# A change to a kernel

A Trainium2 kernel in raw Bass. Each change is traced through the code before it is run; then its result is given, and at the end why.

## The kernel

This version passes the check below. Parts that the changes do not touch are left out, as marked.

~~~python
from contextlib import ExitStack
import math
import numpy as np
import concourse.bass as bass
from concourse import mybir
from concourse.alu_op_type import AluOpType as ALU
ACT = mybir.ActivationFunctionType
AX = mybir.AxisListType
F32, F16, BF16 = mybir.dt.float32, mybir.dt.float16, mybir.dt.bfloat16
I32, U32 = mybir.dt.int32, mybir.dt.uint32
P = 128
B, T, D = 8, 512, 256
N_TOK = B * T
N_TILES = N_TOK // P
QT = T // P
C = D // P
# ... lines 17 to 19 left out
GROUPS = len(GROUP_TILES) * HEADS
EPS = 1e-5
# ... lines 22 to 27 left out
W1_SCALE = 64.0
# ... lines 29 to 31 left out
SLOTS = N_TOK // P + E - 1
# ... lines 33 to 37 left out
H1 = 704
FP4_BLOCK = 16
# ... lines 40 to 50 left out
    def __init__(self, per):
        self.per, self.n, self.trip = per, 0, None
    def add(self, k=1):
# ... lines 54 to 62 left out
def wait(eng, sem, value):
    if isinstance(value, int) and value <= 0:
        return
    eng.wait_ge(sem, value)
def layernorm_stats(block, stats, s_bn, n_bn, s_st, s_sd):
    mv, sd = stats["mv"], stats["sd"]
    @block.vector
    def _(dve):
        for t in range(N_TILES):
            if n_bn:
                wait(dve, s_bn, n_bn - N_TILES + t + 1)
            dve.bn_aggr(mv[:, t, :], stats["bn"][:, t, :]).then_inc(s_st, 1)
        dve.wait_ge(s_st, N_TILES)
        dve.tensor_scalar(sd[:, :], mv[:, :, 1], EPS, None, ALU.add).then_inc(s_st, 1)
        dve.wait_ge(s_sd, 1)
        dve.reciprocal(stats["rstd"][:, :], sd[:, :]).then_inc(s_sd, 1)
    @block.scalar
# ... lines 80 to 86 stand in the diff
    if L1:
        AT_1 = (1, 2, 4, 6, 8, 12, 14, 15, 16, 18, 19, 21)
        AT_XT = (19, 20, 22, 23)
        AT_0 = (24, 26, 28, 30, 33, 34, 36, 38, 39, 40, 42, 43)
        AT_PROJ, YT_LAG = (55, 56, 57, 58), 1
    else:
        AT_1, AT_XT, AT_0 = (4, 8, 11, 14), (20, 22, 25, 26), (29, 32, 35, 38)
        AT_PROJ, YT_LAG = (57, 58, 60, 61), 3
# ... lines 95 to 102 left out
    PIECES = 12 if L1 else 4
    S, PT, W, ob = banks[0:2], banks[2:4], banks[5:7], (banks[4], banks[7])
    LOW = F16 if L1 else BF16
    ident_f, ident_b, ident_h, mask = consts["ident_f"], consts["ident_b"], consts["ident_h"], consts["mask"]
# ... lines 107 to 135 left out
    s_max = sem("max_ready")
# ... lines 137 to 140 left out
    s_pv = sem("pv_ready")
    s_oev = None if L1 else sem("head_out_taken")
    s_st = sem("stack_filled")
# ... lines 144 to 147 left out
    s_xn = sem("xn_ready")
# ... lines 149 to 152 left out
    s_y = sem("y_ready")
# ... lines 154 to 159 left out
    s_one = None if L1 else sem("one_ready")
    s_xs = sem("xn_step")
# ... lines 162 to 167 stand in the diff
        h, r = divmod(k, 3)
        if 0 <= k < GROUPS and r < FILLS:
            out += [("stack", 0, h + 1, r)] if h + 1 < HEADS else [("stack", 1, 0, r) for _ in nxt]
        out += [("piece", 0, 1, p) for p, at in enumerate(AT_1) if at == k]
        for _ in nxt:
            out += [("xT", 1, j) for j, at in enumerate(AT_XT) if at == k]
# ... lines 174 to 178 left out
    TAIL = AT_PROJ[-1] + 1 + LAG_WV
    FILLS_W = FILLS * HEADS + 2 * PIECES + QT + CHUNKS + QT
    assert FILLS_W % 2 == 0
    class Banks:
        def __init__(self):
            self.bank = 0
            self.t = Tally(FILLS_W - FILLS * HEADS)
# ... lines 186 to 194 left out
    def run(eng, prologue, slot, tallies, next_batch=lambda: None, besides=None):
# ... lines 196 to 265 left out
        taken = [None, None]
# ... lines 267 to 425 left out
                           scale=stats["rstd"][:, tile:tile + 1]).then_inc(s_xs, 1)
# ... lines 427 to 456 left out
        run(act, prologue, slot, [work_banks.t], besides=aside and aside[0])
    @block.sync
    def _(sp):
        for n in range(B * HEADS):
            sp.wait_ge(s_stev, n + 1)
            for a in range(2):
                sp.dma_start(stack[64 - 64 * a:128 - 64 * a, n % 2, 2 * T:3 * T],
                             stack[64 * a:64 * a + 64, n % 2, T:2 * T]).then_inc(s_swap[n % 2], 16)
    @block.vector
    def _(dve):
# ... lines 467 to 507 left out
        def take(kind, b, *a):
            bank, n = work_banks.next(kind)
            if kind == "piece":
# ... lines 511 to 527 left out
                else:
                    dve.wait_ge(s_ph, m + 1)
                    dve.tensor_tensor(rest[:, p % 2, :, :], W[bank][:, 0:384].rearrange("p (h d) -> p h d", d=DH0),
                                      parts[:, p % 2, :, 0, :], ALU.subtract).then_inc(s_taken, 1)
            elif kind == "yT":
                c, = a
                wait(dve, s_yTh, b * CHUNKS + c + 1)
                dve.tensor_tensor(yT[:, 1, c, :], W[bank][:, :], yT[:, 0, c, :], ALU.subtract).then_inc(s_yT, 1)
            elif kind == "proj":
# ... lines 537 to 540 left out
                    wait(dve, s_dve, tile + 1)
                x_tile = x_sb[:, bass.ds(tile, 1), :].rearrange("p o d -> p (o d)")
# ... lines 543 to 550 stand in the diff
            dve.tensor_tensor(xn_part[:, j % 2, 1, :], xn[:, j % 2, :], xn_part[:, j % 2, 0, :],
                              ALU.subtract).then_inc(s_xn, 1)
# ... lines 553 to 562 left out
        def rope_sum(p):
            wait(dve, s_w, p + 1)
            wait(dve, s_u, p + 1)
            wait(dve, s_piece, p - 1)
            dve.tensor_tensor(rope_z[:, p % 2, :, :], rope_u[:, p % 2, :, :], rope_w[:, :, :], ALU.add).then_inc(s_z, 1)
# ... lines 568 to 573 stand in the diff
                elif part == "M" and k < GROUPS:
                    row_max(b, k // 3, k % 3)
                elif part == "N" and k + 1 in AT_XT and not last:
                    normalize(b + 1, AT_XT.index(k + 1))
                elif part == "L" and 0 <= k - LAG_LO < GROUPS:
# ... lines 579 to 582 left out
        run(dve, prologue, slot, [work_banks.t], besides=aside and aside[1])
# ... lines 584 to 696 left out
        run(pool, prologue, slot, [chain], besides=aside and aside[2])
def attention0(block, d, x_sb, x_view, stats, consts, w, zeros, raw, xs, sem, sb, banks, lags, at):
    LAG_M, LAG_S = lags
    LAG_WA, LAG_WV = 0, 1
    AT_1, AT_V, AT_XT, AT_0, AT_PV, AT_OUT, AT_OT, AT_YT, AT_PROJ = at
# ... lines 702 to 704 left out
    PIECES = 4
# ... lines 706 to 711 left out
    S, ST, MT, W, ob = banks[0:2], banks[2:4], banks[4], banks[5:7], banks[7]
    ident_f, ident_b, mask = consts["ident_f"], consts["ident_b"], consts["mask"]
# ... lines 714 to 730 left out
    s_max = sem("max_ready")
# ... lines 732 to 736 left out
    s_pv = sem("quad_pv_ready")
    s_oT = sem("quad_outT_taken")
    s_st = sem("stack_filled")
# ... lines 740 to 743 left out
    s_xn = sem("xn_ready")
# ... lines 745 to 747 left out
    s_y = sem("quad_y_ready")
# ... lines 749 to 771 left out
    bn, mv, sd, rstd = (stats[k] for k in ("bn", "mv", "sd", "rstd"))
# ... lines 773 to 779 left out
        for n, (b0, b1) in enumerate(X_GROUPS):
# ... lines 781 to 802 left out
        for _ in nxt:
# ... lines 804 to 810 left out
    TAIL = AT_PROJ[-1] + 1 + LAG_WV
# ... lines 812 to 814 left out
        def __init__(self):
            self.bank = 0
            self.t = Tally(FILLS_W - HEADS)
# ... lines 818 to 822 left out
    def run(eng, prologue, slot, tallies, next_batch=lambda: None):
# ... lines 824 to 886 left out
        taken = [None, None]
# ... lines 888 to 1040 left out
        def roots(n, t0, t1):
            act.wait_ge(s_var, t1 + n + 1)
            act.activation(sd[:, t0:t1], sd[:, t0:t1], ACT.Sqrt).then_inc(s_root, 1)
# ... lines 1044 to 1157 left out
                dve.bn_stats(stats["bn"][:, bass.ds(tile, 1), :].rearrange("p o d -> p (o d)"),
                             x_sb[:, bass.ds(tile, 1), :].rearrange("p o d -> p (o d)"))
# ... lines 1160 to 1163 left out
                              stats["mv"][:, bass.ds(tile, 1), 0], stats["rstd"][:, bass.ds(tile, 1)],
# ... lines 1165 to 1322 left out
class L1Weights:
    def __init__(self, nc, scope, sem, w_raw):
        self.sb = lambda name, shape, dt: scope.enter_context(nc.sbuf_tensor(name + "_sb", shape, dt, side="right"))
        self.ring = w_raw
        self.w_raw = w_raw[:, :, :].rearrange("p r n -> p (r n)").rearrange("p (c n) -> p c n", c=C)
        self.w_out = self.sb("w_out1", [P, 2, HEADS * DH1 // P, D], F16)
        self.bias = self.sb("bias1", [P, 3 * HEADS * DH1], F32)
        self.bias_out = self.sb("bias_out1", [P, D], F32)
        self.cos = self.sb("cos", [P, 2, QT, DH1], F32)
        self.sin = self.sb("sin", [P, 2, QT, DH1], F32)
        self.s_load = sem("l1_weights_loaded")
        self.s_raw = sem("l1_in_weights_loaded")
        self.loads = 0
# ... lines 1336 to 1339 left out
    def load_rest(self, sp, d, part):
# ... lines 1341 to 1345 left out
        if part > 1:
            t = part - 2
            rest = [(dst[:, t, :, :], src[t].rearrange("(j p) n -> p j n", p=P))
                    for dst, src in ((self.cos, d["cos"]), (self.sin, d["sin"]))]
# ... lines 1350 to 1356 stand in the diff
    bn, mv, sd, rstd = (stats[k] for k in ("bn", "mv", "sd", "rstd"))
    s_scaled = sem("l1_value_bias_scaled")
    s_hi = sem("l1_weights_high_ready")
    s_out = sem("l1_out_weights_loaded")
    w_out = l1.w_out
    w_out_raw = raw_scope.enter_context(nc.sbuf_tensor("w_out_raw1_sb", [P, HEADS * DH1 // P, D], F32))
    s_sum = [sem(f"results_added{b}") for b in range(B)]
    s_bn = sem("row_stats_taken1")
    s_var = sem("row_variances1")
    s_sd = sem("row_roots1")
    neg = stats["neg"]
    def add_results(pool, t):
        pool.indirect_dma_start(x_sb[:, t, :], None, ys[:, :], bass.IndirectOffsetOnAxis(ap=pos[:, t:t + 1], axis=0),
                                compute_op=ALU.add).then_inc(s_sum[t // QT], 16)
    def partial_stats(dve, b):
        dve.wait_ge(s_sum[b], 16 * QT)
        for t in range(b * QT, (b + 1) * QT):
            dve.bn_stats(bn[:, t, :], x_sb[:, t, :]).then_inc(s_bn, 1)
    def variances(dve, group):
        n, t0, t1 = group
# ... lines 1377 to 1381 left out
    def roots(act, group):
        n, t0, t1 = group
        act.wait_ge(s_var, t1 + n + 1)
        act.activation(sd[:, t0:t1], sd[:, t0:t1], ACT.Sqrt).then_inc(s_sd, 1)
    def invert(dve, group):
        n, t0, t1 = group
# ... lines 1388 to 1395 left out
        def _(dve):
            for c in range(C):
                dve.wait_ge(s_hi, c + 1)
                dve.scalar_tensor_tensor(out=w_in[:, 1, c, :], in0=w_raw[:, c, :], scalar=W1_SCALE,
                                         in1=w_in[:, 0, c, :], op0=ALU.mult, op1=ALU.subtract)
            dve.wait_ge(s_hi, C + 1)
            dve.scalar_tensor_tensor(out=w_out[:, 1, :, :], in0=w_out_raw[:, :, :], scalar=W1_SCALE,
                                     in1=w_out[:, 0, :, :], op0=ALU.mult, op1=ALU.subtract)
            partial_stats(dve, 0)
            variances(dve, GROUP_A)
            invert(dve, GROUP_A)
        @block.sync
        def _(sp):
            sp.dma_start(w_out_raw[:, :, :], d["w_out1"].rearrange("(c p) n -> p c n", p=P)).then_inc(s_out, 16)
            sp.wait_ge(l1.s_load, 16 * l1.loads)
        @block.gpsimd
        def _(pool):
            for t in range(QT):
                add_results(pool, t)
            pool.wait_ge(l1.s_load, 16 * l1.loads)
            v = bias[:, 2 * HEADS * DH1:]
            pool.tensor_scalar(v, v, V_SCALE, 1.0, ALU.mult, ALU.mult).then_inc(s_scaled, 1)
        @block.scalar
        def _(act):
            act.wait_ge(l1.s_raw, 16 * L1_PARTS)
            for c in range(C):
                act.activation(w_in[:, 0, c, :], w_raw[:, c, :], ACT.Copy, scale=W1_SCALE).then_inc(s_hi, 1)
            act.wait_ge(s_out, 16)
            act.activation(w_out[:, 0, :, :], w_out_raw[:, :, :], ACT.Copy, scale=W1_SCALE).then_inc(s_hi, 1)
            roots(act, GROUP_A)
    raw_scope.close()
    AT_B = 0
    def act_aside(act, k):
# ... lines 1429 to 1432 left out
    def dve_aside(dve, k):
# ... lines 1434 to 1442 left out
        if k == GROUPS - 1:
            invert(dve, GROUP_C)
    def pool_aside(pool, k):
        if AT_B <= k < AT_B + QT:
# ... lines 1447 to 1456 stand in the diff
        for m, bank in ((0, "L0_ffn_gate_bank"), (1, "L0_ffn_up_bank")):
            sp.dma_start(raw[:, :, m, :], d[bank][e].rearrange("(c p) n -> p c n", p=P)).then_inc(s_raw[e % RAW_RING], 16)
# ... lines 1459 to 1461 left out
def moe(nc, d, x_sb, stats, consts, pos, xs, raw, l1_scope, sem, tensors, s_ln):
    ys = nc.dram_tensor("sorted_results", (SLOTS * P, D), F32).ap()
    gu_store = nc.dram_tensor("quantized_gate_up", (P, 2 * C * 2 * H1), F16).ap()
    dn_store = nc.dram_tensor("quantized_down", (P, H1_TILES * D), F32).ap()
    ident_f, ident_h = consts["ident_f"], consts["ident_h"]
    with ExitStack() as scope:
        sb = tensors(scope)
        w_gu = sb("w_gu", [P, 2, E, C, 2 * H0], F16)
        w_dn = sb("w_dn", [P, 2, E, H0 // P, D], F16)
# ... lines 1471 to 1480 left out
        banks = [scope.enter_context(nc.psum_tensor(f"moe_bank{i}", [P, 512], F32)) for i in range(8)]
# ... lines 1482 to 1487 left out
def moe_route(nc, d, x_sb, stats, ident_f, sem, sb, s_ln, xs, raw, w_gu, w_dn, pos, places, gather, routes, tile_expert, banks):
    H_RING = 3
    SIZES = (4, 6, 6, 6, 6, 4)
    FIRST = [sum(SIZES[:g]) for g in range(len(SIZES))]
    LAST = [a + n - 1 for a, n in zip(FIRST, SIZES)]
# ... lines 1493 to 1507 left out
    rows = sb("rows", [P, N_TILES, 2 * D], F16)
# ... lines 1509 to 1519 left out
    s_h = sem("h_ready")
# ... lines 1521 to 1542 left out
    after = range(ALONG, E * W_PIECES)
# ... lines 1544 to 1546 left out
        def _(sp):
            sp.dma_start(gate[:, :, :], d["gate_wT"].rearrange("(c p) e -> p c e", p=P)).then_inc(s_gate, 16)
            for dst, src in ((tri[:, :], d["tri"]), (ones[:, :], d["ones"]), (rank[:, :], d["rank"]), (tile_no[:, :, :], d["tile_no"]),
                             (row_no[:, :], d["row_no"]), (upto[:, :, :], d["upto"]), (begins[:, :], d["begins"]),
                             (expert_at[:, :], d["expert_at"])):
                sp.dma_start(dst, src).then_inc(s_small, 16)
            for e in range(RAW_RING, E):
                sp.wait_ge(s_wlo, (e - RAW_RING) * W_PIECES + 2)
                load_expert(sp, d, w_raw, s_raw, e, (False,))
                sp.wait_ge(s_wlo, (e - RAW_RING) * W_PIECES + 3)
                load_expert(sp, d, w_raw, s_raw, e, (True,))
            sp.wait_ge(s_small, 128)
# ... lines 1559 to 1566 left out
            def step(ins):
                nonlocal n
                ins.then_inc(s_d, 1)
                n += 1
                dve.wait_ge(s_d, n)
# ... lines 1572 to 1709 left out
        def _(pool):
            for g, k in enumerate(SIZES):
                pool.wait_ge(s_pos, g + 1)
                for t in range(FIRST[g], FIRST[g] + k):
                    pool.wait_ge(s_rows, t + 1)
                    pool.indirect_dma_start(xs[:, :], bass.IndirectOffsetOnAxis(ap=pos[:, t:t + 1], axis=0),
                                            rows[:, t, :], None).then_inc(s_scat, 16)
            pool.wait_ge(s_scat, 16 * N_TILES)
            pool.wait_ge(s_pos, len(SIZES) + 1)
            for t in range(2):
                gather(pool, t)
def moe_experts(nc, d, l1, ident_f, ident_h, gu_store, dn_store, sem, sb, xs, ys, w_gu, w_dn, pos, x_in, s_in, gather, routes, tile_expert,
# ... lines 1722 to 1724 left out
    silu = sb("silu", [P, 2, H0], F32)
# ... lines 1726 to 1729 left out
    s_xt = sem("rows_transposed")
    s_xT = sem("xT_moe_ready")
    s_gu = sem("gate_up_ready")
    s_silu = sem("silu_ready")
# ... lines 1734 to 1736 left out
    s_ht = sem("hidden_transposed")
    s_hT = sem("hidT_ready")
    s_y = sem("down_ready")
    s_yc = sem("y_moe_ready")
    s_out = [sem("y_stored_even"), sem("y_stored_odd")]
    XT, HT, GATE, UP, Y = banks[0], banks[1], banks[2:4], banks[4:6], banks[6:8]
    stage = sb("quantized_stage", [P, 2, 2 * C * P], F16)
    scale = sb("w_scale", [P, H1_TILES * D // FP4_BLOCK], F32)
    inv = sb("w_inv", [P, H1_TILES * D // FP4_BLOCK], F32)
    flat = l1.ring[:, :, :].rearrange("p r n -> p (r n)")
    RAW = H1_TILES * D
    raw, quot, magic = (flat[:, k * RAW:(k + 1) * RAW] for k in range(3))
# ... lines 1749 to 1772 left out
    def run(eng, step):
        for s in range(-1, SLOTS + 3):
            step(s, s % 2, s // 2)
    def on(t):
        return 0 <= t < SLOTS
    with nc.Block() as block:
        @block.sync
        def _(sp):
            def step(s, r, half):
                t = s - 3
                if on(t):
                    wait(sp, s_yc, t + 1)
                    sp.dma_start(ys[bass.ds(t * P, P), :], y[:, 1 - r, :]).then_inc(s_out[1 - r], 16)
# ... lines 1786 to 1924 left out
        def _(pool):
            for t in range(2, SLOTS):
                wait(pool, s_xt, t - 1)
                gather(pool, t)
        @block.vector
        def _(dve):
# ... lines 1931 to 1935 left out
            def quantize(m, g):
# ... lines 1937 to 1951 left out
                elif g == 5:
                    group = [lambda: dve.tensor_tensor(q, q, e, ALU.subtract)]
                else:
                    group = [lambda: dve.tensor_tensor(blocks_of(src), blocks_of(q), per_block(sc), ALU.mult)]
# ... lines 1956 to 1970 left out
            def step(s, r, half):
# ... lines 1972 to 1988 left out
                if m and m[0] < 2:
                    wait(dve, s_wh, m[0] + 1)
                    dve.tensor_tensor(w_part[:, 1, :], raw, w_part[:, 0, :], ALU.subtract).then_inc(s_wl, 1)
                if on(s):
                    wait(dve, s_silu, s + 1)
# ... lines 1994 to 1998 left out
def blocks_of(a):
    return a.rearrange("p (b k) -> p b k", k=FP4_BLOCK)
def per_block(a, rows=P):
    return a.unsqueeze(2).to_broadcast([rows, a.shape[1], FP4_BLOCK])
def fp4_quotients(dve, src, scale, inv, xn, e):
    return [
        lambda: dve.tensor_reduce(scale, blocks_of(src), AX.X, ALU.max, apply_absolute_value=True),
        lambda: dve.tensor_scalar(scale, scale, 1.0 / 6.0, 1e-12, ALU.mult, ALU.max),
        lambda: dve.reciprocal(inv, scale),
        lambda: dve.scalar_tensor_tensor(out=blocks_of(xn), in0=blocks_of(src), scalar=1.0 - 2.0 ** -24,
                                         in1=per_block(inv), op0=ALU.mult, op1=ALU.mult),
        lambda: dve.tensor_scalar(e.bitcast(I32), xn.bitcast(I32), 0x7F800000, None, ALU.bitwise_and),
# ... lines 2011 to 2243 stand in the diff
            return ctx.enter_context(nc.semaphore(name))
        def tensors(scope):
            return lambda name, shape, dt: scope.enter_context(nc.sbuf_tensor(name + "_sb", shape, dt))
        sb = tensors(ctx)
        x_sb = sb("x_sb", [P, N_TILES, D], F32)
        consts = {k: sb(k, [P, P], dt) for k, dt in
                  (("ident_f", F32), ("ident_b", BF16), ("ident_h", F16), ("mask", BF16))}
        stats = {"bn": sb("bn", [P, N_TILES, 6], F32), "mv": sb("mv", [P, N_TILES, 2], F32),
                 "sd": sb("sd", [P, N_TILES], F32), "rstd": sb("rstd", [P, N_TILES], F32), "neg": sb("neg", [P, N_TILES], F32)}
        x_view = d["L0_attn_x"].rearrange("b (t p) d -> p (b t) d", p=P)
        out_view = out.rearrange("b (t p) d -> p (b t) d", p=P)
        xs = nc.dram_tensor("sorted_rows", (SORTED, 2 * D), F16).ap()
        pos = sb("pos", [P, N_TILES], I32)
        s_ln = [(sem(f"ln_stats{n}"), sem(f"ln_root{n}")) for n in range(2)]
        raw_scope = ctx.enter_context(ExitStack())
        raw = {"ring": tensors(raw_scope)("w_raw", [P, RAW_RING, GU_LEN + DN_LEN], F32),
               "loaded": [sem(f"expert_loaded{r}") for r in range(RAW_RING)]}
        with ExitStack() as scope:
            psb = tensors(scope)
            banks = [scope.enter_context(nc.psum_tensor(f"a0_bank{i}", [P, 512], F32)) for i in range(8)]
# ... lines 2264 to 2271 left out
            al_k = psb("al_k", [P, QT, HEADS, 6], BF16)
            with nc.Block() as block:
                attention0(block, d, x_sb, x_view, stats, consts,
                           {"in": w_in, "out": w_out, "in_raw": w_raw, "out_raw": w_out_raw, "lora_a": lora_a, "lora_b": lora_b,
                            "alibi_q": al_q, "alibi_k": al_k},
# ... lines 2277 to 2285 stand in the diff
        v = v.astype(np.float32)
        hi = v.astype(bf)
        r = v - hi.astype(np.float32)
        mid = r.astype(bf)
        return [hi, mid, (r - mid.astype(np.float32)).astype(bf)]
# ... lines 2291 to 2301 left out
    pos = np.arange(T, dtype=np.float32)
# ... lines 2303 to 2339 left out
~~~

## The check

Each version is built for the chip and then run in the instruction-level simulator with its race detector on. The run must end, and the outputs must be finite and agree with the reference within bounds. A version can fail by a data race, a semaphore race, a deadlock, NaN or inf, wrong values, a read of memory that it has not written, or a refusal by the build. The simulator fills memory that was never written with NaN and refuses most reads of bytes that still belong to an earlier tile.

## Change 1, to the kernel above

~~~diff
--- before.py
+++ after.py
@@ -80,7 +80,7 @@
     def _(act):
         act.wait_ge(s_st, N_TILES + 1)
         act.activation(sd[:, :], sd[:, :], ACT.Sqrt).then_inc(s_sd, 1)
-def attention(block, layer, x_sb, stats, consts, w, sem, sb, banks, aside=None):
+def attention(block, layer, x_sb, stats, consts, w, sem, sb, banks, aside=None, behind=None):
     LAG_T, LAG_HI, LAG_LO, LAG_PV, LAG_WA, LAG_WV = LAGS[layer]
     LAG_OUT = LAG_PV + 3
     L1 = layer == 1
@@ -162,6 +162,7 @@
     s_u = sem("rope_cos_ready")
     s_z = sem("rope_ready")
     s_w = sem("rope_sin_ready")
+    after = behind and behind(s_pv)
     def work(k, last):
         out = []
         nxt = [] if last else [1]
@@ -543,8 +544,10 @@
                 dve.scalar_tensor_tensor(out=x_tile, in0=W[bank][:, 0:D], scalar=1.0 / (W1_SCALE * V_SCALE), in1=x_tile,
                                          op0=ALU.mult, op1=ALU.add).then_inc(s_proj, 1)
                 wait(dve, s_proj, tile + 1)
-                dve.bn_stats(stats["bn"][:, bass.ds(tile, 1), :].rearrange("p o d -> p (o d)"),
-                             x_sb[:, bass.ds(tile, 1), :].rearrange("p o d -> p (o d)"))
+                taken = dve.bn_stats(stats["bn"][:, bass.ds(tile, 1), :].rearrange("p o d -> p (o d)"),
+                                     x_sb[:, bass.ds(tile, 1), :].rearrange("p o d -> p (o d)"))
+                if b == B - 1:
+                    taken.then_inc(after.s_st, 1)
         def normalize(b, j):
             tile = b * QT + j
             wait(dve, s_xs, tile * 2 + 2)
@@ -568,6 +571,8 @@
         def slot(cur, off, k, last):
             b = cur + off
             h, r = divmod(k - LAG_OUT, 3)
+            if b == B - 1 and k == AT_PROJ[0] + LAG_WV:
+                after.head(dve)
             for part in DVE_ORDER[layer]:
                 if part == "O" and r == 0 and 0 <= h < HEADS:
                     take_out(b, h)
@@ -1350,7 +1355,7 @@
         for dst, src in rest:
             sp.dma_start(dst, src).then_inc(self.s_load, 16)
         self.loads += len(rest)
-def l1_attention(nc, d, x_sb, stats, consts, pos, ys, l1, raw_scope, sem, psb, scope):
+def l1_attention(nc, d, x_sb, stats, consts, pos, ys, l1, raw_scope, sem, psb, scope, ffn):
     banks = [scope.enter_context(nc.psum_tensor(f"a1_bank{i}", [P, 512], F32)) for i in range(8)]
     w_in = l1.sb("w_in1", [P, 2, C, 3 * HEADS * DH1], F16)
     w_raw, bias = l1.w_raw, l1.bias
@@ -1447,10 +1452,16 @@
             add_results(pool, QT + k - AT_B)
         if 20 <= k < 20 + N_TILES - 2 * QT:
             add_results(pool, 2 * QT + k - 20)
+    made = []
+    def behind(s_pv):
+        scope.close()
+        made.append(ffn(s_pv))
+        return made[0]
     with nc.Block() as block:
         attention(block, 1, x_sb, stats, consts,
                   {"in": w_in, "out": w_out, "bias": bias, "bias_out": l1.bias_out, "root_ready": s_sd, "cos": l1.cos, "sin": l1.sin},
-                  lambda n: sem(n + "_a1"), psb, banks, (act_aside, dve_aside, pool_aside))
+                  lambda n: sem(n + "_a1"), psb, banks, (act_aside, dve_aside, pool_aside), behind=behind)
+        made[0].program(block)
 def load_expert(sp, d, w_raw, s_raw, e, down=(False, True)):
     raw = w_raw[:, e % RAW_RING, 0:GU_LEN].rearrange("p (c m n) -> p c m n", c=C, m=2)
     if False in down:
@@ -2011,233 +2022,269 @@
         lambda: dve.tensor_scalar(e, e, 1.0, MAGIC, ALU.max, ALU.mult),
     ]
 GRID_SHIFT = 2.0 ** 22
-def fp4_ffn(nc, gu_store, dn_store, x_sb, stats, consts, sem, tensors, s_ln, out_view):
+class Fp4Ffn:
+    def __init__(self, *args):
+        self.head, self.program, self.s_st = fp4_ffn(*args)
+def fp4_ffn(nc, gu_store, dn_store, x_sb, stats, consts, sem, sb, scope, s_ln, s_pv, out_view):
     ident_f = consts["ident_f"]
     RT, LAST, PIECES = H1_TILES, H1_LAST, H1_PIECES
     NP = len(PIECES)
-    with ExitStack() as scope:
-        sb = tensors(scope)
-        w_gu = sb("w_gu1", [P, 2, C, 2 * H1], F16)
-        w_dn = sb("w_dn1", [P, RT, D], F32)
-        neg_mean = sb("neg_mean", [P, N_TILES], F32)
-        gu_bank = [scope.enter_context(nc.psum_tensor(f"gu_bank{j}", [P, 512], F32)) for j in range(NP)]
-        xt_bank = scope.enter_context(nc.psum_tensor("xt_bank", [P, 512], F32))
-        ht_bank = scope.enter_context(nc.psum_tensor("ht_bank", [P, 1024], F32))
-        y_bank = [scope.enter_context(nc.psum_tensor(f"y_bank{j}", [P, 512], F32)) for j in range(2)]
-        s_gu_in, s_dn_in = sem("gate_up_weights_loaded"), sem("down_weights_loaded")
-        with nc.Block() as block:
-            layernorm_stats(block, stats, None, 0, *s_ln)
-            @block.sync
-            def _(sp):
-                for a in range(2):
-                    sp.dma_start(w_gu[:, a, :, :], gu_store.rearrange("p (a c n) -> p a c n", a=2, c=C)[:, a, :, :]).then_inc(s_gu_in, 16)
-                full = (RT - 1) * D
-                sp.dma_start(w_dn[:, 0:RT - 1, :].rearrange("p k n -> p (k n)"), dn_store[:, 0:full]).then_inc(s_dn_in, 16)
-                sp.dma_start(w_dn[0:LAST, RT - 1, :], dn_store[0:LAST, full:]).then_inc(s_dn_in, 16)
-            @block.vector
-            def _(dve):
-                dve.wait_ge(s_ln[1], 2)
-                dve.scalar_tensor_tensor(out=neg_mean[:, :], in0=stats["mv"][:, :, 0], scalar=-1.0, in1=stats["rstd"][:, :],
-                                         op0=ALU.mult, op1=ALU.mult)
-        sb = tensors(scope)
-        V = H1 + D
-        NB = V // FP4_BLOCK
-        AHEAD = 4
-        pair = sb("pair", [P, 2, V], F32)
-        quot = sb("pair_quot", [P, 2, V], F32)
-        magic = sb("pair_magic", [P, 2, V], F32)
-        scale = sb("pair_scale", [P, 2, NB], F32)
-        inv = sb("pair_inv", [P, 2, NB], F32)
-        dq = sb("pair_q", [P, 2, V], F32)
-        xqT = sb("x_qT", [P, 2, 2, C, P], F16)
-        silu = sb("silu1", [P, 2, H1], F32)
-        hqT = sb("h_qT", [P, 2, RT * P], F32)
-        s_xn = sem("x_norm_ready")
-        s_max = sem("pair_max_ready")
-        s_scale = sem("pair_scale_ready")
-        s_inv = sem("pair_inv_ready")
-        s_quot = sem("pair_quotients_ready")
-        s_magic = sem("pair_magic_ready")
-        s_near = sem("pair_difference_ready")
-        s_round = sem("pair_rounded")
-        s_dq = sem("pair_quantized")
-        s_xt = sem("x_q_transposed")
-        s_xh = sem("x_qT_high_ready")
-        s_xl = sem("x_qT_low_ready")
-        s_gu = sem("gate_up_piece_ready")
-        s_silu = sem("silu_piece_ready")
-        s_h = sem("h_piece_ready")
-        s_ht = sem("h_q_transposed")
-        s_hqT = sem("h_qT_ready")
-        s_y = sem("ffn_out_ready")
-        s_res = sem("x_final")
-        s_out = sem("out_stored")
-        HEAD, TAIL = 4, N_TILES - AHEAD
-        assert (TAIL - HEAD) % 2 == 0
-        def run(eng, step):
-            for s in range(-AHEAD, HEAD):
-                step(s, s % 2)
-            with eng.Fori(0, (TAIL - HEAD) // 2) as i:
-                step(i * 2 + HEAD, 0)
-                step(i * 2 + HEAD + 1, 1)
-            for s in range(TAIL, N_TILES + 4):
-                step(s, s % 2)
-        def on(t):
-            return not isinstance(t, int) or 0 <= t < N_TILES
-        def columns(u):
-            return 0 if on(u) else H1, V if on(u + AHEAD) else H1
-        def token(a, t):
-            return a[:, bass.ds(t, 1), :].rearrange("p o d -> p (o d)")
-        with nc.Block() as block:
-            @block.tensor
-            def _(pe):
-                PASSES = ((0, 0), (0, 1), (1, 0))
-                def step(s, r):
-                    t = s + 1
-                    if on(t):
-                        wait(pe, s_dq, t + 1)
-                        wait(pe, s_xl, t)
-                        for c in range(C):
-                            last = pe.transpose(xt_bank[:, c * P:(c + 1) * P],
-                                                dq[:, 1 - r, H1 + c * P:H1 + (c + 1) * P], ident_f[:, :])
-                        last.then_inc(s_xt, 1)
-                    t = s - 3
-                    if on(t):
-                        wait(pe, s_dq, t + AHEAD + 1)
-                        wait(pe, s_hqT, t)
-                        for k in range(RT):
-                            last = pe.transpose(ht_bank[:, k * P:(k + 1) * P], dq[:, 1 - r, k * P:(k + 1) * P], ident_f[:, :])
-                        last.then_inc(s_ht, 1)
-                    if on(s):
-                        wait(pe, s_xl, s + 1)
-                        if isinstance(s, int) and s == 0:
-                            wait(pe, s_gu_in, 32)
-                        for j, (n0, n1) in enumerate(PIECES):
-                            wait(pe, s_h, s * NP - NP + j + 1)
-                            terms = [(a, b, c) for a, b in PASSES for c in range(C)]
-                            for k, (a, b, c) in enumerate(terms):
-                                last = pe.matmul(gu_bank[j][:, 0:2 * (n1 - n0)], xqT[:, r, a, c, :],
-                                                 w_gu[:, b, c, 2 * n0:2 * n1], start=k == 0, stop=k == len(terms) - 1)
-                            last.then_inc(s_gu, 1)
-                    if on(t):
-                        wait(pe, s_hqT, t + 1)
-                        if isinstance(t, int) and t == 0:
-                            wait(pe, s_dn_in, 32)
-                        wait(pe, s_res, t - 1)
-                        for k in range(RT):
-                            rows = P if k < RT - 1 else LAST
-                            last = pe.matmul(y_bank[1 - r][:, 0:D], hqT[0:rows, 1 - r, k * P:(k + 1) * P],
-                                             w_dn[0:rows, k, :], start=k == 0, stop=k == RT - 1)
-                        last.then_inc(s_y, 1)
-                run(pe, step)
-            @block.scalar
-            def _(act):
-                def step(s, r):
-                    t = s + 1
-                    if on(t):
-                        wait(act, s_xt, t + 1)
-                        wait(act, s_gu, t * NP - NP)
-                        act.activation(xqT[:, 1 - r, 0, :, :].rearrange("p c n -> p (c n)"), xt_bank[:, 0:D],
-                                       ACT.Copy).then_inc(s_xh, 1)
-                    t = s - 3
-                    if on(t):
-                        wait(act, s_ht, t + 1)
-                        wait(act, s_y, t - 1)
-                        act.activation(hqT[:, 1 - r, :], ht_bank[:, 0:RT * P], ACT.Copy).then_inc(s_hqT, 1)
-                    if on(s):
-                        for j, (n0, n1) in enumerate(PIECES):
-                            wait(act, s_gu, s * NP + j + 1)
-                            wait(act, s_h, s * NP - 2 * NP + j + 1)
-                            act.activation(silu[:, r, n0:n1], gu_bank[j][:, 0:n1 - n0], ACT.Silu,
-                                           scale=1.0 / W1_SCALE).then_inc(s_silu, 1)
-                    u = s - 1
-                    if on(u) or on(u + AHEAD):
-                        lo, hi = columns(u)
-                        wait(act, s_quot, u + AHEAD + 1)
-                        act.activation(magic[:, 1 - r, lo:hi], quot[:, 1 - r, lo:hi], ACT.Abs, scale=GRID_SHIFT).then_inc(s_magic, 1)
-                    t = s + AHEAD
-                    if on(t):
-                        wait(act, s_quot, t - 1)
-                        act.activation(pair[:, r, H1:V], token(x_sb, t), ACT.Identity,
-                                       bias=neg_mean[:, bass.ds(t, 1)], scale=stats["rstd"][:, bass.ds(t, 1)]).then_inc(s_xn, 1)
-                run(act, step)
-            @block.vector
-            def _(dve):
-                def step(s, r):
-                    def product(j):
-                        if on(s):
-                            n0, n1 = PIECES[j]
-                            wait(dve, s_silu, s * NP + j + 1)
-                            dve.scalar_tensor_tensor(out=pair[:, r, n0:n1], in0=gu_bank[j][:, n1 - n0:2 * (n1 - n0)],
-                                                     scalar=1.0 / W1_SCALE, in1=silu[:, r, n0:n1],
-                                                     op0=ALU.mult, op1=ALU.mult).then_inc(s_h, 1)
-                    def x_low():
-                        t = s + 1
-                        if on(t):
-                            wait(dve, s_xh, t + 1)
-                            dve.tensor_tensor(xqT[:, 1 - r, 1, :, :].rearrange("p c n -> p (c n)"), xt_bank[:, 0:D],
-                                              xqT[:, 1 - r, 0, :, :].rearrange("p c n -> p (c n)"),
-                                              ALU.subtract).then_inc(s_xl, 1)
-                    def residual():
-                        t = s - 4
-                        if on(t):
-                            wait(dve, s_y, t + 1)
-                            dve.tensor_tensor(token(x_sb, t), y_bank[r][:, 0:D], token(x_sb, t), ALU.add).then_inc(s_res, 1)
-                    u = s - 1
-                    n = u + AHEAD
-                    if not (on(u) or on(u + AHEAD)):
-                        product(0), product(1), product(2), x_low(), residual()
-                        return
+    w_gu = sb("w_gu1", [P, 2, C, 2 * H1], F16)
+    w_dn = sb("w_dn1", [P, RT, D], F32)
+    neg_mean = sb("neg_mean", [P, N_TILES], F32)
+    gu_bank = [scope.enter_context(nc.psum_tensor(f"gu_bank{j}", [P, 512], F32)) for j in range(NP)]
+    xt_bank = scope.enter_context(nc.psum_tensor("xt_bank", [P, 512], F32))
+    ht_bank = scope.enter_context(nc.psum_tensor("ht_bank", [P, 1024], F32))
+    y_bank = [scope.enter_context(nc.psum_tensor(f"y_bank{j}", [P, 512], F32)) for j in range(2)]
+    s_gu_in, s_dn_in = sem("gate_up_weights_loaded"), sem("down_weights_loaded")
+    V = H1 + D
+    NB = V // FP4_BLOCK
+    AHEAD = 4
+    pair = sb("pair", [P, 2, V], F32)
+    quot = sb("pair_quot", [P, 2, V], F32)
+    magic = sb("pair_magic", [P, 2, V], F32)
+    scale = sb("pair_scale", [P, 2, NB], F32)
+    inv = sb("pair_inv", [P, 2, NB], F32)
+    dq = sb("pair_q", [P, 2, V], F32)
+    xqT = sb("x_qT", [P, 2, 2, C, P], F16)
+    silu = sb("silu1", [P, 2, H1], F32)
+    hqT = sb("h_qT", [P, 2, RT * P], F32)
+    s_xn = sem("x_norm_ready")
+    s_max = sem("pair_max_ready")
+    s_scale = sem("pair_scale_ready")
+    s_inv = sem("pair_inv_ready")
+    s_quot = sem("pair_quotients_ready")
+    s_magic = sem("pair_magic_ready")
+    s_near = sem("pair_difference_ready")
+    s_round = sem("pair_rounded")
+    s_dq = sem("pair_quantized")
+    s_xt = sem("x_q_transposed")
+    s_xh = sem("x_qT_high_ready")
+    s_xl = sem("x_qT_low_ready")
+    s_gu = sem("gate_up_piece_ready")
+    s_silu = sem("silu_piece_ready")
+    s_h = sem("h_piece_ready")
+    s_ht = sem("h_q_transposed")
+    s_hqT = sem("h_qT_ready")
+    s_y = sem("ffn_out_ready")
+    s_res = sem("x_final")
+    s_out = sem("out_stored")
+    HEAD, TAIL = 4, N_TILES - AHEAD
+    assert (TAIL - HEAD) % 2 == 0
+    FIRST = -1
+    def run(eng, step, first=-AHEAD):
+        for s in range(first, HEAD):
+            step(s, s % 2)
+        with eng.Fori(0, (TAIL - HEAD) // 2) as i:
+            step(i * 2 + HEAD, 0)
+            step(i * 2 + HEAD + 1, 1)
+        for s in range(TAIL, N_TILES + 4):
+            step(s, s % 2)
+    def on(t):
+        return not isinstance(t, int) or 0 <= t < N_TILES
+    def columns(u):
+        return 0 if on(u) else H1, V if on(u + AHEAD) else H1
+    def token(a, t):
+        return a[:, bass.ds(t, 1), :].rearrange("p o d -> p (o d)")
+    s_st, s_sd = s_ln
+    mv, sd, rstd = stats["mv"], stats["sd"], stats["rstd"]
+    def part(t0):
+        return 0 if t0 == 0 else 1
+    def counted(t0):
+        return 0 if t0 == 0 else 1 + QT
+    def roots(act, t0, t1):
+        act.wait_ge(s_st, t1 + counted(t0) + 1)
+        act.activation(sd[:, t0:t1], sd[:, t0:t1], ACT.Sqrt).then_inc(s_sd, 1)
+    def stats_of(dve, t0, t1):
+        if t0:
+            dve.wait_ge(s_st, t0 + counted(t0))
+        for t in range(t0, t1):
+            dve.bn_aggr(mv[:, t, :], stats["bn"][:, t, :]).then_inc(s_st, 1)
+        dve.wait_ge(s_st, t1 + counted(t0))
+        dve.tensor_scalar(sd[:, t0:t1], mv[:, t0:t1, 1], EPS, None, ALU.add).then_inc(s_st, 1)
+        if t0 == 0:
+            inverse(dve, t0, t1)
+    def inverse(dve, t0, t1):
+        n = 3 * part(t0)
+        dve.wait_ge(s_sd, n + 1)
+        dve.reciprocal(rstd[:, t0:t1], sd[:, t0:t1]).then_inc(s_sd, 1)
+        dve.wait_ge(s_sd, n + 2)
+        dve.scalar_tensor_tensor(out=neg_mean[:, t0:t1], in0=mv[:, t0:t1, 0], scalar=-1.0, in1=rstd[:, t0:t1],
+                                 op0=ALU.mult, op1=ALU.mult).then_inc(s_sd, 1)
+    def dve_step(dve, s, r):
+        def product(j):
+            if on(s):
+                n0, n1 = PIECES[j]
+                wait(dve, s_silu, s * NP + j + 1)
+                dve.scalar_tensor_tensor(out=pair[:, r, n0:n1], in0=gu_bank[j][:, n1 - n0:2 * (n1 - n0)],
+                                         scalar=1.0 / W1_SCALE, in1=silu[:, r, n0:n1],
+                                         op0=ALU.mult, op1=ALU.mult).then_inc(s_h, 1)
+        def x_low():
+            t = s + 1
+            if on(t):
+                wait(dve, s_xh, t + 1)
+                dve.tensor_tensor(xqT[:, 1 - r, 1, :, :].rearrange("p c n -> p (c n)"), xt_bank[:, 0:D],
+                                  xqT[:, 1 - r, 0, :, :].rearrange("p c n -> p (c n)"),
+                                  ALU.subtract).then_inc(s_xl, 1)
+        def residual():
+            t = s - 4
+            if on(t):
+                wait(dve, s_y, t + 1)
+                dve.tensor_tensor(token(x_sb, t), y_bank[r][:, 0:D], token(x_sb, t), ALU.add).then_inc(s_res, 1)
+        u = s - 1
+        n = u + AHEAD
+        if not (on(u) or on(u + AHEAD)):
+            product(0), product(1), product(2), x_low(), residual()
+            return
+        lo, hi = columns(u)
+        b0, b1 = lo // FP4_BLOCK, hi // FP4_BLOCK
+        sc, q, e = scale[:, 1 - r, b0:b1], quot[:, 1 - r, lo:hi], magic[:, 1 - r, lo:hi]
+        if on(u):
+            wait(dve, s_h, u * NP + NP)
+        if on(u + AHEAD):
+            wait(dve, s_xn, n + 1)
+        src = pair[:, 1 - r, lo:hi]
+        wait(dve, s_dq, n - 1)
+        dve.tensor_reduce(sc, blocks_of(src), AX.X, ALU.max, apply_absolute_value=True).then_inc(s_max, 1)
+        x_low()
+        wait(dve, s_max, n + 1)
+        dve.tensor_scalar(sc, sc, 1.0 / 6.0, 1e-12, ALU.mult, ALU.max).then_inc(s_scale, 1)
+        product(0)
+        wait(dve, s_scale, n + 1)
+        dve.reciprocal(inv[:, 1 - r, b0:b1], sc).then_inc(s_inv, 1)
+        product(1)
+        wait(dve, s_inv, n + 1)
+        dve.scalar_tensor_tensor(out=blocks_of(q), in0=blocks_of(src), scalar=1.0 - 2.0 ** -24,
+                                 in1=per_block(inv[:, 1 - r, b0:b1]), op0=ALU.mult, op1=ALU.mult).then_inc(s_quot, 1)
+        product(2)
+        residual()
+        wait(dve, s_magic, n + 1)
+        dve.scalar_tensor_tensor(out=q, in0=e, scalar=1.5 * GRID_SHIFT, in1=q,
+                                 op0=ALU.max, op1=ALU.subtract).then_inc(s_near, 1)
+        wait(dve, s_near, n + 1)
+        dve.scalar_tensor_tensor(out=q, in0=e, scalar=1.5 * GRID_SHIFT, in1=q,
+                                 op0=ALU.max, op1=ALU.subtract).then_inc(s_round, 1)
+    def head(dve):
+        dve.wait_ge(s_pv, B * GROUPS)
+        stats_of(dve, 0, N_TILES - QT)
+        for s in range(-AHEAD, FIRST):
+            dve_step(dve, s, s % 2)
+    def program(block):
+        @block.tensor
+        def _(pe):
+            PASSES = ((0, 0), (0, 1), (1, 0))
+            def step(s, r):
+                t = s + 1
+                if on(t):
+                    wait(pe, s_dq, t + 1)
+                    wait(pe, s_xl, t)
+                    for c in range(C):
+                        last = pe.transpose(xt_bank[:, c * P:(c + 1) * P],
+                                            dq[:, 1 - r, H1 + c * P:H1 + (c + 1) * P], ident_f[:, :])
+                    last.then_inc(s_xt, 1)
+                t = s - 3
+                if on(t):
+                    wait(pe, s_dq, t + AHEAD + 1)
+                    wait(pe, s_hqT, t)
+                    for k in range(RT):
+                        last = pe.transpose(ht_bank[:, k * P:(k + 1) * P], dq[:, 1 - r, k * P:(k + 1) * P], ident_f[:, :])
+                    last.then_inc(s_ht, 1)
+                if on(s):
+                    wait(pe, s_xl, s + 1)
+                    if isinstance(s, int) and s == 0:
+                        wait(pe, s_gu_in, 32)
+                    for j, (n0, n1) in enumerate(PIECES):
+                        wait(pe, s_h, s * NP - NP + j + 1)
+                        terms = [(a, b, c) for a, b in PASSES for c in range(C)]
+                        for k, (a, b, c) in enumerate(terms):
+                            last = pe.matmul(gu_bank[j][:, 0:2 * (n1 - n0)], xqT[:, r, a, c, :],
+                                             w_gu[:, b, c, 2 * n0:2 * n1], start=k == 0, stop=k == len(terms) - 1)
+                        last.then_inc(s_gu, 1)
+                if on(t):
+                    wait(pe, s_hqT, t + 1)
+                    if isinstance(t, int) and t == 0:
+                        wait(pe, s_dn_in, 32)
+                    wait(pe, s_res, t - 1)
+                    for k in range(RT):
+                        rows = P if k < RT - 1 else LAST
+                        last = pe.matmul(y_bank[1 - r][:, 0:D], hqT[0:rows, 1 - r, k * P:(k + 1) * P],
+                                         w_dn[0:rows, k, :], start=k == 0, stop=k == RT - 1)
+                    last.then_inc(s_y, 1)
+            run(pe, step)
+        @block.scalar
+        def _(act):
+            def step(s, r):
+                t = s + 1
+                if on(t):
+                    wait(act, s_xt, t + 1)
+                    wait(act, s_gu, t * NP - NP)
+                    act.activation(xqT[:, 1 - r, 0, :, :].rearrange("p c n -> p (c n)"), xt_bank[:, 0:D],
+                                   ACT.Copy).then_inc(s_xh, 1)
+                t = s - 3
+                if on(t):
+                    wait(act, s_ht, t + 1)
+                    wait(act, s_y, t - 1)
+                    act.activation(hqT[:, 1 - r, :], ht_bank[:, 0:RT * P], ACT.Copy).then_inc(s_hqT, 1)
+                if on(s):
+                    for j, (n0, n1) in enumerate(PIECES):
+                        wait(act, s_gu, s * NP + j + 1)
+                        wait(act, s_h, s * NP - 2 * NP + j + 1)
+                        act.activation(silu[:, r, n0:n1], gu_bank[j][:, 0:n1 - n0], ACT.Silu,
+                                       scale=1.0 / W1_SCALE).then_inc(s_silu, 1)
+                if isinstance(s, int) and s == -1:
+                    roots(act, N_TILES - QT, N_TILES)
+                if isinstance(s, int) and s == HEAD - 1:
+                    act.wait_ge(s_sd, 6)
+                u = s - 1
+                if on(u) or on(u + AHEAD):
                     lo, hi = columns(u)
-                    b0, b1 = lo // FP4_BLOCK, hi // FP4_BLOCK
-                    sc, q, e = scale[:, 1 - r, b0:b1], quot[:, 1 - r, lo:hi], magic[:, 1 - r, lo:hi]
-                    if on(u):
-                        wait(dve, s_h, u * NP + NP)
-                    if on(u + AHEAD):
-                        wait(dve, s_xn, n + 1)
-                    src = pair[:, 1 - r, lo:hi]
-                    wait(dve, s_dq, n - 1)
-                    dve.tensor_reduce(sc, blocks_of(src), AX.X, ALU.max, apply_absolute_value=True).then_inc(s_max, 1)
-                    x_low()
-                    wait(dve, s_max, n + 1)
-                    dve.tensor_scalar(sc, sc, 1.0 / 6.0, 1e-12, ALU.mult, ALU.max).then_inc(s_scale, 1)
-                    product(0)
-                    wait(dve, s_scale, n + 1)
-                    dve.reciprocal(inv[:, 1 - r, b0:b1], sc).then_inc(s_inv, 1)
-                    product(1)
-                    wait(dve, s_inv, n + 1)
-                    dve.scalar_tensor_tensor(out=blocks_of(q), in0=blocks_of(src), scalar=1.0 - 2.0 ** -24,
-                                             in1=per_block(inv[:, 1 - r, b0:b1]), op0=ALU.mult, op1=ALU.mult).then_inc(s_quot, 1)
-                    product(2)
-                    residual()
-                    wait(dve, s_magic, n + 1)
-                    dve.scalar_tensor_tensor(out=q, in0=e, scalar=1.5 * GRID_SHIFT, in1=q,
-                                             op0=ALU.max, op1=ALU.subtract).then_inc(s_near, 1)
-                    wait(dve, s_near, n + 1)
-                    dve.scalar_tensor_tensor(out=q, in0=e, scalar=1.5 * GRID_SHIFT, in1=q,
-                                             op0=ALU.max, op1=ALU.subtract).then_inc(s_round, 1)
-                run(dve, step)
-            @block.gpsimd
-            def _(pool):
-                def step(s, r):
-                    u = s - 1
-                    n = u + AHEAD
-                    if not (on(u) or on(u + AHEAD)):
-                        return
-                    lo, hi = columns(u)
-                    wait(pool, s_round, n + 1)
-                    wait(pool, s_xt, min(n - 1, N_TILES) if isinstance(n, int) else n - 1)
-                    wait(pool, s_ht, n - 5)
-                    pool.tensor_tensor(blocks_of(dq[:, 1 - r, lo:hi]), blocks_of(quot[:, 1 - r, lo:hi]),
-                                       per_block(scale[:, 1 - r, lo // FP4_BLOCK:hi // FP4_BLOCK]),
-                                       ALU.mult).then_inc(s_dq, 1)
-                run(pool, step)
-            @block.sync
-            def _(sp):
-                with sp.Fori(0, N_TILES) as t:
-                    sp.wait_ge(s_res, t + 1)
-                    sp.dma_start(token(out_view, t), token(x_sb, t)).then_inc(s_out, 16)
-                sp.wait_ge(s_out, 16 * N_TILES)
+                    wait(act, s_quot, u + AHEAD + 1)
+                    act.activation(magic[:, 1 - r, lo:hi], quot[:, 1 - r, lo:hi], ACT.Abs, scale=GRID_SHIFT).then_inc(s_magic, 1)
+                t = s + AHEAD
+                if on(t):
+                    wait(act, s_quot, t - 1)
+                    act.activation(pair[:, r, H1:V], token(x_sb, t), ACT.Identity,
+                                   bias=neg_mean[:, bass.ds(t, 1)], scale=stats["rstd"][:, bass.ds(t, 1)]).then_inc(s_xn, 1)
+            roots(act, 0, N_TILES - QT)
+            act.wait_ge(s_sd, 3)
+            run(act, step)
+        @block.vector
+        def _(dve):
+            def step(s, r):
+                if isinstance(s, int) and s == 1:
+                    inverse(dve, N_TILES - QT, N_TILES)
+                dve_step(dve, s, r)
+            stats_of(dve, N_TILES - QT, N_TILES)
+            run(dve, step, FIRST)
+        @block.gpsimd
+        def _(pool):
+            def step(s, r):
+                u = s - 1
+                n = u + AHEAD
+                if not (on(u) or on(u + AHEAD)):
+                    return
+                lo, hi = columns(u)
+                wait(pool, s_round, n + 1)
+                wait(pool, s_xt, min(n - 1, N_TILES) if isinstance(n, int) else n - 1)
+                wait(pool, s_ht, n - 5)
+                pool.tensor_tensor(blocks_of(dq[:, 1 - r, lo:hi]), blocks_of(quot[:, 1 - r, lo:hi]),
+                                   per_block(scale[:, 1 - r, lo // FP4_BLOCK:hi // FP4_BLOCK]),
+                                   ALU.mult).then_inc(s_dq, 1)
+            pool.wait_ge(s_pv, B * GROUPS)
+            run(pool, step)
+        @block.sync
+        def _(sp):
+            sp.wait_ge(s_pv, B * GROUPS)
+            for a in range(2):
+                sp.dma_start(w_gu[:, a, :, :], gu_store.rearrange("p (a c n) -> p a c n", a=2, c=C)[:, a, :, :]).then_inc(s_gu_in, 16)
+            full = (RT - 1) * D
+            sp.dma_start(w_dn[:, 0:RT - 1, :].rearrange("p k n -> p (k n)"), dn_store[:, 0:full]).then_inc(s_dn_in, 16)
+            sp.dma_start(w_dn[0:LAST, RT - 1, :], dn_store[0:LAST, full:]).then_inc(s_dn_in, 16)
+            with sp.Fori(0, N_TILES) as t:
+                sp.wait_ge(s_res, t + 1)
+                sp.dma_start(token(out_view, t), token(x_sb, t)).then_inc(s_out, 16)
+            sp.wait_ge(s_out, 16 * N_TILES)
+    return head, program, s_st
 def build(nc, d, out):
     with ExitStack() as ctx:
         def sem(name):
@@ -2277,9 +2324,10 @@
                            zeros, raw, xs, lambda n: sem(n + "_a0"), psb, banks, LAGS0, AT0)
         with ExitStack() as l1_scope:
             ys, l1, gu_store, dn_store = moe(nc, d, x_sb, stats, consts, pos, xs, raw, l1_scope, sem, tensors, s_ln[0])
-            with ExitStack() as scope:
-                l1_attention(nc, d, x_sb, stats, consts, pos, ys, l1, raw_scope, sem, tensors(scope), scope)
-        fp4_ffn(nc, gu_store, dn_store, x_sb, stats, consts, sem, tensors, s_ln[1], out_view)
+            with ExitStack() as scope, ExitStack() as ffn_scope:
+                l1_attention(nc, d, x_sb, stats, consts, pos, ys, l1, raw_scope, sem, tensors(scope), scope,
+                             lambda s_pv: Fp4Ffn(nc, gu_store, dn_store, x_sb, stats, consts, sem, tensors(ffn_scope), ffn_scope,
+                                                 s_ln[1], s_pv, out_view))
 def host_constants():
     bf = mybir.dt.np(BF16)
     def three(v):
~~~

### Trace

1. The hunks, in order.
- `attention` gains `behind`.
- `after = behind and behind(s_pv)` runs after attention's allocations; it closes `scope` and builds the FFN's tensors and semaphores.
- The proj `bn_stats` gains `then_inc(after.s_st, 1)` under `if b == B - 1`.
- The DVE `slot` calls `after.head(dve)` at `k == AT_PROJ[0] + LAG_WV` of the last batch.
- `l1_attention` gains `ffn`, and `made[0].program(block)` joins the attention block.
- `fp4_ffn` loses its two blocks and `layernorm_stats`. New are `roots`, `stats_of`, `inverse`, `head` on `s_st`, `s_sd`, `s_pv`. SBUF: `w_gu`, `w_dn`, `neg_mean`, `pair`, `quot`, `magic`, `scale`, `inv`, `dq`, `xqT`, `silu`, `hqT`. PSUM: `gu_bank`, `xt_bank`, `ht_bank`, `y_bank`.
- `build` opens `ffn_scope` inside `l1_scope`.

2. Aliasing. `behind` calls `scope.close()` and then allocates. `scope` held the eight `a1_bank` tensors and everything made through `psb`. The FFN takes 3 + 1 + 2 + 2 = 8 banks, with three pieces as `product(0..2)` shows, so it covers all of PSUM. Its SBUF tensors come from the same side as the freed attention tensors and so land on their bytes. Both programs now run in one block. The two block ends that separated them are gone, and only explicit waits remain: `s_pv >= B * GROUPS` on DVE, Pool and SP.

3. Space. Per partition `w_gu` is 2·2·1408·2 = 11264 B. `pair`, `quot`, `magic` and `dq` are 2·960·4 = 7680 B each, 30720 B in all. `silu` is 5632 B, `xqT` 2048 B, `w_dn` and `hqT` 6144 B each for six row tiles. That is about 63 KiB, now beside the right-side `l1` tensors (`w_in1`, `w_out1`, biases, tables). Their sizes rest on `DH1`, which is left out, so the total cannot be formed.

4. Is `b == B - 1` true at trace time? The body of `run` is left out. Whether middle batches run in a hardware loop, with a peeled last batch (`last`), cannot be seen. The trace continues with the last batch as the integer 7.

5. Count of `s_st`. `s_ln[1]` starts at 0. DVE reaches `head` at slot 55 + `LAG_WV`, ahead of that slot's parts, so before the first proj of batch 7.
- `stats_of(dve, 0, 28)`: 28 `bn_aggr` bring 28, the wait is 28, the `+EPS` brings 29.
- `roots(act, 0, 28)` waits 28 + 0 + 1 = 29.
- Four proj `bn_stats` of batch 7 bring 33.
- `stats_of(dve, 28, 32)` waits 28 + 5 = 33, four `bn_aggr` bring 37, the wait is 32 + 5 = 37, `+EPS` brings 38.
- `roots(act, 28, 32)` waits 32 + 5 + 1 = 38.
All increments come from DVE and each wait names the exact total. The four increments past 29 come after `head`, which itself waits on ACT's root. The counts agree.

6. Count of `s_sd`. Root 1, reciprocal 2, `neg_mean` 3; ACT waits 3 before its first `Identity`. At ACT step −1 the second root brings 4. At DVE step 1 `inverse` waits 4, brings 5, waits 5, brings 6. ACT waits 6 at step 3, and tile 28 is first normalised at step 24. ACT's step −1 is past its wait for 3, so value 4 has one source.

7. Can `head` deadlock? It blocks DVE on `s_sd >= 1`. ACT gives that only after its whole attention stream. The question is whether ACT's tail needs DVE work after slot 55 + `LAG_WV`. The proj fill is taken by DVE (`kind == "proj"`), and the yT high parts on ACT belong to earlier slots by `YT_LAG`. ACT's `take` is left out, so a wait there on proj cannot be seen. Inside `head`, steps −3 and −2 need `s_xn` 1 and 2 and `s_magic` 1 and 2. ACT gives these at steps −4 to −2 with only `s_quot` waits. `wait(dve, s_dq, n - 1)` is −1 and 0 and drops out. PE's first FFN wait, `s_dq >= 1` at step −1, follows its four proj fills. Fills 3 and 4 need DVE to free a `W` bank, which it does after `head` returns. No cycle shows in the printed lines.

8. SBUF written early. ACT writes `pair[:, :, H1:V]` and `magic`, and DVE writes `scale`, `inv`, `quot` and `neg_mean` during `head`. Pool writes `dq`. SP writes `w_gu` and `w_dn` right after `s_pv >= B * GROUPS`. At that point the attention tail is still running: `take_out`, the transposes into yT, the `yT` high and low writes, and the proj matmuls that read `yT`. None of those is ordered against SP's loads, since the only wait is on `s_pv`. Safety depends on which attention tensors lie under the first 63 KiB. The allocation lines of `attention` are left out, so an overlap with `yT` or the head outputs can be neither shown nor excluded.

9. PSUM, the first FFN write. At step −1 PE runs `pe.transpose(xt_bank[:, c * P:(c + 1) * P], ...)` after `wait(pe, s_dq, 1)`; `wait(pe, s_xl, 0)` drops out. `s_dq` 1 follows DVE's step −3 in `head`, before any proj take. With allocation in the same order, `xt_bank` is the fourth bank, attention's `PT[1]`. Its last readers feed the PV matmuls that PE already waited for, so this write is clear of `W = banks[5:7]`.

10. PSUM, later writes. `gu_bank` (banks 0 to 2, `S` and `PT[0]`) is written at step 0 after `s_xl >= 1`. DVE gives that at step −1, behind all four proj takes in its queue. `ht_bank` (banks 4 and 5) and `y_bank` (6 and 7) cover `W` and are first written at step 3. By then PE has waited on `s_h`, given by DVE products issued after the proj takes, and DVE itself passed `wait(dve, s_proj, tile + 1)` for tile 31. That orders the reads of `W` before these writes.

11. Statistics reused. `head` reads `stats["bn"]` for tiles 0 to 27, whose proj `bn_stats` carry no increment for b < 7. The Trainium skill's "VectorE: DVE Perf Modes" warns that a same-engine read after write needs a semaphore or an intervening op. The block end used to give that order. Now `head` waits only on `s_pv`, a PE semaphore. Tile 27's `bn_stats` was issued nearly a full batch earlier. Later DVE increments (`s_taken`) were waited on by PE before the last `s_pv`, which gives a chain back to DVE. Writes to `rstd` for tiles 0 to 27 follow reads by ACT in normalisation of batches up to 6, and `s_pv` of batch 7 lies downstream of those. Tiles 28 to 31 follow likewise through `s_xs`.

12. `x_sb` reads. ACT reads tiles 0 to 27 after `s_sd >= 3`, and tiles 28 to 31 after `s_sd >= 6`, which follows `s_st >= 33`. Both chains pass the proj writes.

13. Weighing. The semaphore counts close in steps 5 and 6, the PSUM reuse in steps 9 and 10, and no deadlock shows. No fault is certain from the printed lines. The riskiest new access is SP's load of `w_gu` and `w_dn`, with the early `pair`, `quot` and `dq` writes, over freed attention bytes. Its only guard is `sp.wait_ge(s_pv, B * GROUPS)`, which closes it if the tail tensors lie above that range. A race there ranks first among the possible faults, then a space refusal, then a deadlock in ACT's tail. The forecast is a pass, with modest confidence.

Verdict before the run: it passes the check (chance of passing: 50 in 100).

### Result

The version passed the check.

## Why change 1 passed

A near version failed with a data race:

~~~text
RaceCondition: Single-core race (core 0)
READ(bn_sb) without proper synchronization with prior op WRITE(bn_sb) which is DVE instruction #3332, but this READ is only synchronized with DVE instructions through #3331.
Prior Instruction I-41768 : DVE BNStats wait:S[x_updated_a1]>=32 out=[dt.float32@bn_sb_set+186:[[192, 128], [1, 6]]] in=[dt.float32@x_sb_sb_set+7936:[[8192, 128], [1, 256]]] 
Current Instruction I-44034 : DVE BNStatsAggregate out=[dt.float32@mv_sb_set+62:[[64, 128], [1, 2]]] in=[dt.float32@bn_sb_set+186:[[192, 128], [1, 6]]]  update:S[ln_stats1]++1
~~~

From that version to this one:

~~~diff
--- before.py
+++ after.py
@@ -545,6 +545,8 @@
                                          op0=ALU.mult, op1=ALU.add).then_inc(s_proj, 1)
                 wait(dve, s_proj, tile + 1)
-                dve.bn_stats(stats["bn"][:, bass.ds(tile, 1), :].rearrange("p o d -> p (o d)"),
-                             x_sb[:, bass.ds(tile, 1), :].rearrange("p o d -> p (o d)"))
+                taken = dve.bn_stats(stats["bn"][:, bass.ds(tile, 1), :].rearrange("p o d -> p (o d)"),
+                                     x_sb[:, bass.ds(tile, 1), :].rearrange("p o d -> p (o d)"))
+                if b == B - 1:
+                    taken.then_inc(after.s_st, 1)
         def normalize(b, j):
             tile = b * QT + j
@@ -2023,5 +2025,5 @@
 class Fp4Ffn:
     def __init__(self, *args):
-        self.head, self.program = fp4_ffn(*args)
+        self.head, self.program, self.s_st = fp4_ffn(*args)
 def fp4_ffn(nc, gu_store, dn_store, x_sb, stats, consts, sem, sb, scope, s_ln, s_pv, out_view):
     ident_f = consts["ident_f"]
@@ -2089,11 +2091,15 @@
     def part(t0):
         return 0 if t0 == 0 else 1
+    def counted(t0):
+        return 0 if t0 == 0 else 1 + QT
     def roots(act, t0, t1):
-        act.wait_ge(s_st, t1 + part(t0) + 1)
+        act.wait_ge(s_st, t1 + counted(t0) + 1)
         act.activation(sd[:, t0:t1], sd[:, t0:t1], ACT.Sqrt).then_inc(s_sd, 1)
     def stats_of(dve, t0, t1):
+        if t0:
+            dve.wait_ge(s_st, t0 + counted(t0))
         for t in range(t0, t1):
             dve.bn_aggr(mv[:, t, :], stats["bn"][:, t, :]).then_inc(s_st, 1)
-        dve.wait_ge(s_st, t1 + part(t0))
+        dve.wait_ge(s_st, t1 + counted(t0))
         dve.tensor_scalar(sd[:, t0:t1], mv[:, t0:t1, 1], EPS, None, ALU.add).then_inc(s_st, 1)
         if t0 == 0:
@@ -2279,5 +2285,5 @@
                 sp.dma_start(token(out_view, t), token(x_sb, t)).then_inc(s_out, 16)
             sp.wait_ge(s_out, 16 * N_TILES)
-    return head, program
+    return head, program, s_st
 def build(nc, d, out):
     with ExitStack() as ctx:
~~~

The weakest place was the read of `stats["bn"]` for tiles 28 to 31. In the earlier kernel the block end after attention ordered the proj `bn_stats` writes before `layernorm_stats` read them. The change removes that block end. DVE now goes from the attention tail straight into `stats_of(dve, N_TILES - QT, N_TILES)`.

The rule comes from the Trainium skill's "VectorE: DVE Perf Modes": the per-op drain does not make a same-engine read after write safe, while a semaphore does. Two lines supply it: `taken.then_inc(after.s_st, 1)` on each proj `bn_stats` of the last batch, and `dve.wait_ge(s_st, t0 + counted(t0))`. `head` leaves `s_st` at 28 + 1 = 29, four increments bring 33, and the wait asks 28 + 5 = 33.

The near version lacked both. Its message names the pair. I-41768 writes `bn_sb_set+186`, tile 31 at 6 values each, after `x_updated_a1>=32`. I-44034 reads the same bytes, synchronized only through #3331. That wait covered the residual add just before it, which likely explains why tiles 28 to 30 were not flagged, but not the last `bn_stats`, #3332.

The skill notes that one intervening DVE op also removed the stale read, and at least three `bn_aggr` stand between these two. Harm on a chip is not run, and the simulator pass does not settle it.

The trace in hindsight. One figure is off: the FFN tensors of step 3, with `scale`, `inv` and `neg_mean` added, sum to 63,040 B, about 61.6 KiB, not the 63 KiB that steps 3 and 8 give. Step 2 listed only the `s_pv` waits as what remains between the two programs and left out the `s_st` wait. Step 5 decided it: its count of 29, 33, 37 and 38 holds, and the wait for 33 is the line the near version lacked. The trace counted that wait but never named it as the guard of `bn` for tiles 28 to 31. Step 11 applied the read-after-write rule only to tiles 0 to 27, and step 13 ranked SP's weight loads as the riskiest access. Steps 3, 4, 7 and 8 rested on left-out lines, and steps 9 and 10 on a guessed bank order. The pass settles, for the simulator, that space sufficed, `b == B - 1` fired, ACT's tail did not deadlock and the early writes raced with nothing.

To carry over. When a change merges two blocks, list each buffer written last before the removed block end and read first after it, same-engine DVE pairs included.
